# A change to a kernel

A Trainium2 kernel in raw Bass for eight cores. Each change is traced through the code before it is run; then its result is given, and at the end why.

## The inputs

From the reference program:

~~~python
kernel_name = 'mk_seq_postln_d1_jaxref_1024_450b25'
~~~

The reference program's inputs, by name, type and shape, before any split over the cores:

~~~text
L0_attn_input_tensor: float32 [8, 4096, 1024]
L0_attn_ln_gamma: float32 [1024]
L0_attn_ln_beta: float32 [1024]
L0_attn_W_in: float32 [1024, 4232]
L0_attn_b_in: float32 [4232]
L0_attn_A_log: float32 [8]
L0_attn_D_skip: float32 [8]
L0_attn_dt_bias: float32 [8]
L0_attn_W_out: float32 [2048, 1024]
L0_attn_b_out: float32 [1024]
L0_ffn_U1: float32 [1024, 256]
L0_ffn_V1: float32 [256, 4096]
L0_ffn_b1: float32 [4096]
L0_ffn_U2: float32 [4096, 256]
L0_ffn_V2: float32 [256, 1024]
L0_ffn_b2: float32 [1024]
~~~

## The kernel

This version passes the check below. Parts that the changes do not touch are left out, as marked.

~~~python
import numpy as np
from contextlib import ExitStack
import concourse.bass as bass
import concourse.mybir as mybir
from concourse.bass import AP
from concourse.bass_utils import run_bass_kernel_spmd
F32 = mybir.dt.float32
I32 = mybir.dt.int32
AF = mybir.ActivationFunctionType
ALU = mybir.AluOpType
D = 1024
SEQ = 4096
HEADS = 8
T = 512
NT = SEQ // T
NC = 4
EPS = 1e-5
RING = 6
WZ, WX, WO, WU2, WU1, WV1, WV2, WP = 0, 16, 32, 48, 56, 58, 66, 68
TZ, TX, TO = WZ, WX, WO
TP = 48
PAIR = {1: 4, 2: 5, 3: 3, 4: 0, 5: 1, 6: 6, 7: 2}
RAW = {1: 0, 2: 2, 6: 3}
COMB = {4: 0, 5: 1, 7: 2, 3: 3}
def build_nc():
    nc = bass.Bass("TRN2", target_bir_lowering=False)
    ctx = ExitStack()
    def din(name, shape):
        return nc.dram_tensor(name, shape, F32, kind="ExternalInput")
    dx = din("x", [SEQ, D])
    dxf = din("xf", [8, 128, SEQ])
    dw = din("wst", [84, 128, 1024])
    dwbc = din("wbc", [128, 8, 128])
    dwdt = din("wdt", [128, 8, 8])
    dbz = din("bz", [128, 16])
    dbx = din("bx", [1, 2048])
# ... lines 37 to 50 left out
    dout = nc.dram_tensor("out", [SEQ, D], F32, kind="ExternalOutput")
    dscr = nc.dram_tensor("scr", [2, 8, T], F32, kind="Internal")
    dwt = nc.dram_tensor("wt", [64, 128, 1024], F32, kind="Internal")
    def sb(name, *shape):
        return ctx.enter_context(nc.sbuf_tensor(name, list(shape), F32))
    uT = [sb("uT0", 128, 8, T), sb("uT1", 128, 8, T)]
    xst = [sb("xst0", 128, 1024), sb("xst1", 128, 1024)]
    r = sb("r", 128, NC, 1024)
    sz = [sb("sz0", 128, 4, T), sb("sz1", 128, 4, T)]
    xs = [sb("xs0", 128, NC, 512), sb("xs1", 128, NC, 512)]
    M = [sb("M0", 128, 2, 2, 384), sb("M1", 128, 2, 2, 384)]
    W = sb("W", 128, 2, 384)
    abc = sb("abc", 128, 2, T)
    S = sb("S", 128, 4608)
    MV = [sb("MV0", 128, T), sb("MV1", 128, T)]
# ... lines 66 to 68 left out
    ring = sb("ring", 128, RING, 1024)
    wbc = sb("wbcS", 128, 8, 128)
    wdt = sb("wdtS", 128, 8, 8)
    PT = sb("PT", 128, 2, T)
    Hs = sb("Hs", 128, 4, T)
# ... lines 74 to 106 left out
    tw = [S[:, i * 2048:(i + 1) * 2048].rearrange("p (a b) -> p a b", a=4) for i in range(2)]
    tw += [uT[1][:, i * 4:(i + 1) * 4, :] for i in range(2)]
    Wf = xst[1]
    Rb, Mb = xst[0][:, 0:512], xst[0][:, 512:1024]
    QT = PT
    PS = ctx.enter_context(nc.psum_tensor("PS", [128, 4096], F32))
    def ps(bank, n=512, off=0, p0=0, pn=128):
        return PS[p0:p0 + pn, bank * 512 + off:bank * 512 + off + n]
    def sem(name):
        return ctx.enter_context(nc.semaphore(name))
    pe_lnb, pe_dt, pe_bc, pe_z, pe_atm, pe_btm, pe_g = (
        sem(n) for n in ("pe_lnb", "pe_dt", "pe_bc", "pe_z", "pe_atm", "pe_btm", "pe_g"))
    pe_t, pe_p, pe_h, pe_q, pe_f, pe_xs, pe_y, pe_hinc, pe_o = (
        sem(n) for n in ("pe_t", "pe_p", "pe_h", "pe_q", "pe_f", "pe_xs", "pe_y", "pe_hinc", "pe_o"))
    pe_zp, pe_xp, pe_op = (sem(n) for n in ("pe_zp", "pe_xp", "pe_op"))
    v_u = sem("v_u")
    v_pro, v_st, v_dg, v_na, v_bc, v_a, v_stk, v_gb = (
        sem(n) for n in ("v_pro", "v_st", "v_dg", "v_na", "v_bc", "v_a", "v_stk", "v_gb"))
    v_x1T, v_e, v_mv, v_m, v_qt, v_xs, v_f, v_out, v_g, v_h, v_o, v_x1 = (
        sem(n) for n in ("v_x1T", "v_e", "v_mv", "v_m", "v_qt", "v_xs", "v_f", "v_out", "v_g", "v_h",
                         "v_o", "v_x1"))
    v_zc, v_xp, v_op, v_s3, v_sy, v_su, v_hp = (
        sem(n) for n in ("v_zc", "v_xp", "v_op", "v_s3", "v_sy", "v_su", "v_hp"))
    s_pro, s_l, s_w, s_z, s_e, s_mv, s_p, s_gelu, s_rm, s_uT, s_zc = (
        sem(n) for n in ("s_pro", "s_l", "s_w", "s_z", "s_e", "s_mv", "s_p", "s_gelu", "s_rm", "s_uT", "s_zc"))
    g_bw, g_b2, g_u, g_tw = (sem(n) for n in ("g_bw", "g_b2", "g_u", "g_tw"))
    d_res, d_out, d_scr, d_r, d_xf, d_abc = (
        sem(n) for n in ("d_res", "d_out", "d_scr", "d_r", "d_xf", "d_abc"))
    d_xst = [sem("d_xst%d" % i) for i in range(2)]
    d_tl, d_ts = ([sem("%s%d" % (n, i)) for i in range(4)] for n in ("d_tl", "d_ts"))
    d_w = [sem("d_w%d" % i) for i in range(RING)]
    d_late, d_xf0 = sem("d_late"), sem("d_xf0")
    d_row = [sem("d_row%d" % i) for i in range(NC)]
    n_res, n_late = 12, 6
    d_ts_all = [16 * (6 + 4)] * 4
    def zbase(j, q):
        return 28 * (j - 1) + 7 * q
    def xbase(j, g):
        return 14 * (j - 1) + 7 * g
    def z_weights(j, q, ns):
        return [((dw, WZ + 4 * q + RAW[n]) if n in RAW else (dwt, TZ + 4 * q + COMB[n]), pe_zp, zbase(j, q) + n)
                for n in ns]
    def o_weights(j, q, ns):
        return [((dw, WO + 4 * q + RAW[n]) if n in RAW else (dwt, TO + 4 * q + COMB[n]), pe_op, zbase(j, q) + n)
                for n in ns]
    def x_weights(j, g, ns):
        out = []
        for n in ns:
            for h in range(2):
                if n in RAW:
                    place = (dw, WX + 8 * g + 4 * h + RAW[n])
                else:
                    place = (dwt, TX + 8 * g + 4 * h + COMB[n])
                out.append((place, pe_xp, xbase(j, g) + n))
        return out
    first, rest = (1, 2, 3, 4), (5, 6, 7)
    stream = []
# ... lines 164 to 170 left out
    n_first = len(stream)
    for j in range(1, NT + 1):
        if j < NT:
            stream += z_weights(j, 0, first + rest)
        stream += [((dw, WU1 + i), pe_p, 2 * j) for i in range(2)]
# ... lines 176 to 180 left out
        stream += [((None, 15), pe_q, 16 * j)]
        if j < NT:
            stream += x_weights(j, 0, (1,))
        stream += [((dw, WV2 + i), pe_f, 4 * j) for i in range(2)]
        if j < NT:
            stream += x_weights(j, 0, first[1:] + rest) + z_weights(j, 1, first + rest)
            stream += o_weights(j, 0, first + rest) + z_weights(j, 2, first + rest)
# ... lines 188 to 194 left out
    def sync_program(e):
        for dst, src in (
            (ident[:], dident.ap()), (ones[:], dones.ap()), (gam[:], dgam.ap()), (bet[:], dbet.ap()),
            (wdt[:], dwdt.ap()), (wbc[:], dwbc.ap()), (bdt[:], dbdt.ap()), (dtb[:], ddtb.ap()),
            (Acol[:], dalog.ap()), (bBs[:], dbB.ap()), (bCs[64:128], dbC.ap()), (bz[:], dbz.ap()),
        ):
            e.dma_start(out=dst, in_=src).then_inc(d_res, 16)
        for n, ((tensor, place), _, _) in enumerate(stream):
# ... lines 203 to 217 left out
                            in_=AP(dwt, (TP + place) * 131072, [[1024, 128], [1, 512]])).then_inc(d_w[n % RING], 16)
                e.dma_start(out=ring[:, n % RING, 512:896],
                            in_=AP(dw, (WP + place) * 131072, [[1024, 128], [1, 384]])).then_inc(d_w[n % RING], 16)
                continue
            e.dma_start(out=ring[:, n % RING], in_=AP(tensor, place * 131072, [[1024, 128], [1, 1024]])).then_inc(
                d_w[n % RING], 16)
        e.wait_ge(d_out, 16 * NC * NT)
    def tensor_program(e):
        taken = 0
        def slot():
            nonlocal taken
            n = taken
            taken += 1
            e.wait_ge(d_w[n % RING], landed[n])
            return ring[:, n % RING]
        def ln_broadcast(j):
            e.wait_ge(v_dg, j + 1)
            if j == 1:
                e.wait_ge(v_h, 2)
            elif j:
                e.wait_ge(v_f, 4 * (j - 1))
            e.matmul(ps(6), ones[:, 0:128], Wf[:, 0:512], start=True, stop=True)
            e.matmul(ps(7), ones[:, 0:128], Wf[:, 512:1024], start=True, stop=True).then_inc(pe_lnb, 1)
        def dt_and_bc(j):
            e.wait_ge(s_uT, 8 * j + 8)
            if j:
                e.wait_ge(v_h, 8 * j)
            for k in range(8):
                mm = e.matmul(ps(6, p0=32 * (k % 4), pn=8), wdt[:, k, :], uT[j % 2][:, k, :], start=(k < 4), stop=(k >= 4))
            mm.then_inc(pe_dt, 1)
            for k in range(8):
                mm = e.matmul(ps(7), wbc[:, k, :], uT[j % 2][:, k, :], start=(k == 0), stop=(k == 7))
            mm.then_inc(pe_bc, 1)
        def z_group(q):
            for i in range(4):
                n = 4 * q + i
                if i % 2 == 0:
                    w = [slot(), slot()]
                if i >= 2 or q == 1:
                    e.wait_ge(s_z, n - 1)
                elif q >= 2:
                    e.wait_ge(v_o, 4 * (q - 2) + 3)
                for k in range(8):
                    o = (k % 4) * 256 + (i % 2) * 128
                    mm = e.matmul(ps(i % 2), w[k // 4][:, o:o + 128], uT[0][:, k, :], start=(k == 0), stop=(k == 7))
                mm.then_inc(pe_z, 1)
        def operand(n, a, combined, k, half):
            if n in (1, 2):
                return a[:, k + half * (n - 1), 0:256]
            if n in (5, 7):
                return a[:, k + (half if n == 7 else 0), 256:512]
            return combined[{4: 0, 3: 1, 6: 2}[n]][:, k, :]
        def z_product(j, q, n):
            a, x = ((0, 2) if q == 3 else (2, 0))
            bank = a if n in (1, 3, 5, 7) else x
            sc, vc = 16 * (j - 1) + 4 * q, 12 * (j - 1) + 3 * q
            if n == 3 and q == 0:
                e.wait_ge(v_su, j)
            if n == 5 and q == 0:
                e.wait_ge(v_s3, j)
            if n >= 3:
                done, count = {3: (s_zc, sc + 1), 4: (v_zc, vc + 1), 5: (s_zc, sc + 2),
                               6: (s_zc, sc + 3), 7: (v_zc, vc + 2)}[n]
                e.wait_ge(done, count)
            elif q == 0 and j == 1:
                e.wait_ge(v_o, 16)
            elif q == 0:
# ... lines 285 to 290 left out
            for i in range(2):
                for k in range(4):
                    mm = e.matmul(ps(bank, 256, i * 256), w[:, k * 256 + i * 128:k * 256 + (i + 1) * 128],
                                  operand(n, uT[j % 2], su, k, 4), start=(n in (1, 2, 4) and i == 0 and k == 0),
                                  stop=(k == 3), skip_group_check=True)
            mm.then_inc(pe_zp, 1)
        def x_product(j, g, n):
            bank = 0 if n in (1, 3, 5, 7) else 2
            if n >= 3:
                e.wait_ge(v_xp, xbase(j, g) + n - 2)
            elif g and n == 1:
                e.wait_ge(v_zc, 12 * (j - 1) + 9)
            elif g:
                e.wait_ge(s_zc, 16 * (j - 1) + 12)
            w = [slot(), slot()]
            for i in range(2):
                for k in range(4):
                    mm = e.matmul(ps(bank + i), operand(n, uT[j % 2], su, k, 4)[:, i * 128:(i + 1) * 128],
                                  w[k // 2][:, (k % 2) * 512:(k % 2 + 1) * 512], start=(n in (1, 2, 4) and k == 0),
                                  stop=(k == 3), skip_group_check=True)
            mm.then_inc(pe_xp, 1)
        def o_product(j, q, n):
# ... lines 313 to 331 left out
            for i in range(2):
                for k in range(2):
                    mm = e.matmul(ps(bank + i), operand(n, sz[q % 2], sy, k, 2)[:, i * 128:(i + 1) * 128],
                                  w[:, k * 512:(k + 1) * 512], start=(n in (1, 2, 4) and k == 0),
                                  stop=(k == 1), skip_group_check=True)
            mm.then_inc(pe_op, 1)
# ... lines 338 to 354 left out
        def ffn(j):
            x1T = uT[j % 2]
            e.wait_ge(v_x1, 4 * j + 4)
            for f in range(8):
                if f >= 4:
                    e.wait_ge(v_x1T, 8 * j + f - 3)
                elif f in (0, 2) and j + 1 < NT:
                    done, count = (v_zc, 12 * j + 3) if f == 0 else (s_zc, 16 * j + 4)
                    e.wait_ge(done, count)
# ... lines 364 to 366 left out
            w = [slot(), slot()]
            if j + 1 < NT:
                e.wait_ge(v_gb, j + 2)
            for mt in range(2):
# ... lines 371 to 377 left out
            def hidden(m):
                if m % 4 == 0:
                    w1[m // 4] = slot()
                if m >= 4:
                    e.wait_ge(s_gelu, 32 * j + m - 3)
                for k in range(2):
                    o = (m % 4) * 256 + k * 128
                    mm = e.matmul(ps(m % 4), w1[m // 4][:, o:o + 128], PT[:, k, :], start=(k == 0), stop=(k == 1))
                mm.then_inc(pe_h, 1)
            def second(p):
                w = slot()
                e.wait_ge(v_hp, 16 * j + p + 1)
                for n in (1, 2, 7, 3, 4, 5, 6):
                    o = PAIR[n] * 128
                    mm = e.matmul(ps(4 + (n - 1) // 2, 256, (n - 1) % 2 * 256), w[:, o:o + 128],
                                  operand(n, Hs[:, 2 * (p % 2):2 * (p % 2) + 2], hp[p % 2], 0, 1)
                                  if n in (1, 2, 5, 7) else hp[p % 2][:, {4: 0, 3: 1, 6: 2}[n], :],
                                  start=(p == 0 and n in (1, 3, 5, 7)), stop=(p == 15), skip_group_check=True)
                mm.then_inc(pe_q, 1)
            hidden(0)
# ... lines 398 to 403 left out
        def ffn_out(j):
            w = [slot(), slot()]
            e.wait_ge(v_qt, j + 1)
            for c in range(NC):
                if c >= 2:
                    e.wait_ge(v_f, 4 * j + c - 1)
                for n2 in range(2):
                    for k2 in range(2):
                        mm = e.matmul(ps(4 + 2 * (c % 2) + n2), QT[:, k2, c * 128:(c + 1) * 128],
                                      w[k2][:, n2 * 512:(n2 + 1) * 512], start=(k2 == 0), stop=(k2 == 1))
                mm.then_inc(pe_f, 1)
        def x_group(q):
            w = [slot(), slot(), slot(), slot()]
            for c in range(NC):
                n = 4 * q + c
                if c >= 2 or q == 1:
                    e.wait_ge(v_xs, n - 1)
                elif q >= 2:
                    e.wait_ge(v_o, 4 * (q - 2) + 4)
                for k in range(8):
                    mm = e.matmul(ps(2 + c % 2), uT[0][:, k, c * 128:(c + 1) * 128],
                                  w[k // 2][:, (k % 2) * 512:(k % 2 + 1) * 512], start=(k == 0), stop=(k == 7))
                mm.then_inc(pe_xs, 1)
        def ssm(j, q, b):
            n = 8 * j + 2 * q + b
            X, m, ts = xs[q % 2], M[q % 2], slice(b * 256, (b + 1) * 256)
            if j:
                e.wait_ge(v_xp, xbase(j, q // 2) + ((2, 7) if q % 2 == 0 else (6, 5))[b])
            else:
                e.wait_ge(v_xs, 4 * q + 2 * b + 2)
            e.wait_ge(v_m, n + 1)
            if n % 8:
                e.wait_ge(v_g, n)
            elif j:
                e.wait_ge(v_f, 4 * j)
            else:
                e.wait_ge(v_gb, 1)
            for hh in range(2):
                for pt in range(2):
                    pc = slice(hh * 256 + pt * 128, hh * 256 + (pt + 1) * 128)
                    e.matmul(ps(4 + hh, 256, pt * 256), X[:, 2 * b, pc], m[:, b, hh, 0:256],
                             start=(pt == 0), stop=False, skip_group_check=True)
                    e.matmul(ps(4 + hh, 128, pt * 256 + 128), X[:, 2 * b + 1, pc], m[:, b, hh, 256:384],
                             start=False, stop=False, skip_group_check=True)
            e.wait_ge(v_mv, 4 * j + q + 1)
            if n:
                e.wait_ge(v_h, n)
            for pt in range(2):
                for hh in range(2):
                    hp = slice(hh * 64, (hh + 1) * 64)
                    mm = e.matmul(ps(4 + hh, 256, pt * 256), hS[hp, q, pt * 128:(pt + 1) * 128], MV[q % 2][hp, ts],
                                  start=False, stop=True, skip_group_check=True)
            mm.then_inc(pe_y, 1)
            e.wait_ge(g_bw, 4 * j + q + 1)
            if j + 1 < NT and b == 0 and q == (0 if j else 1):
                e.wait_ge(s_rm, j + 2)
            for s in range(2):
                for hh in range(2):
                    mm = e.matmul(ps(6, 256, 0, hh * 64, 64), Bw[q % 2][:, 2 * b + s, hh, :],
                                  X[:, 2 * b + s, hh * 256:(hh + 1) * 256], start=(s == 0), stop=(s == 1))
            mm.then_inc(pe_hinc, 1)
        def o_group(q):
            w = [slot(), slot(), slot(), slot()]
            for c in range(NC):
                n = 4 * q + c
                e.wait_ge(v_g, 2 * q + c // 2 + 1)
                if c >= 2 or q == 3:
                    e.wait_ge(v_o, n - 1)
                elif c == 0:
                    e.wait_ge(s_z, 4 * (q + 1) + 4)
                else:
                    e.wait_ge(v_xs, 4 * (q + 1) + 4)
                for n2 in range(2):
                    for kk in range(4):
                        o = (kk % 2) * 512
                        mm = e.matmul(ps(2 * (c % 2) + n2), sz[q % 2][:, kk, c * 128:(c + 1) * 128],
                                      w[kk // 2 * 2 + n2][:, o:o + 512], start=(kk == 0), stop=(kk == 3))
                mm.then_inc(pe_o, 1)
        e.wait_ge(d_res, 16 * n_res)
        ln_broadcast(0)
        dt_and_bc(0)
        z_group(0)
        chain(0)
        x_group(0)
        z_group(1)
        ssm(0, 0, 0)
        x_group(1)
        ssm(0, 0, 1)
        o_group(0)
        z_group(2)
        ln_broadcast(1)
        ssm(0, 1, 0)
        x_group(2)
        ssm(0, 1, 1)
        o_group(1)
        z_group(3)
        ssm(0, 2, 0)
        x_group(3)
        ssm(0, 2, 1)
        ssm(0, 3, 0)
        o_group(2)
        ssm(0, 3, 1)
        o_group(3)
        for j in range(1, NT):
            dt_and_bc(j)
            for n in first + rest:
                z_product(j, 0, n)
            chain(j)
            ffn(j - 1)
            x_product(j, 0, 1)
            ffn_out(j - 1)
            x_product(j, 0, 2)
            x_product(j, 0, 3)
            if j + 1 < NT:
                ln_broadcast(j + 1)
            for n in first[3:] + rest:
                x_product(j, 0, n)
# ... lines 521 to 550 left out
            for n in first + rest:
                o_product(j, 3, n)
        ffn(NT - 1)
        ffn_out(NT - 1)
    def vector_program(e):
        e.memset(hS[:], 0.0)
        e.memset(stk[:], 0.0)
        def rsqrt(cs):
            e.drain()
            e.tensor_scalar(nv[:, cs], mv[:, cs, 1], EPS, None, ALU.add)
            e.drain()
            e.tensor_scalar(rs[:, cs].bitcast(I32), nv[:, cs].bitcast(I32), -0.5, float(0x5F3759DF), ALU.mult, ALU.add)
            e.tensor_scalar_mul(nv[:, cs], nv[:, cs], -0.5)
            e.drain()
            for _ in range(3):
                e.tensor_tensor(nt[:, cs], rs[:, cs], rs[:, cs], ALU.mult)
                e.drain()
                e.tensor_tensor(nt[:, cs], nt[:, cs], nv[:, cs], ALU.mult)
                e.drain()
                e.scalar_tensor_tensor(rs[:, cs], nt[:, cs], 1.5, rs[:, cs], ALU.add, ALU.mult)
                e.drain()
        def ln_rows(c, done):
            e.drain()
            for i in range(2):
                for h in range(2):
                    e.bn_stats(bst[:, c + i, h, :], r[:, c + i, h * 512:(h + 1) * 512])
            e.drain()
            for i in range(2):
                e.bn_aggr(mv[:, c + i, :], bst[:, c + i, :, :].rearrange("p a b -> p (a b)"))
            rsqrt(slice(c, c + 2))
            for i in range(c, c + 2):
                e.tensor_scalar(r[:, i, :], r[:, i, :], mv[:, i, 0:1], rs[:, i:i + 1],
                                ALU.subtract, ALU.mult).then_inc(done, 1)
        def row_stats(j, c):
            if j:
                e.wait_ge(d_xst[c % 2], 16 * (2 * (j - 1) + c // 2 + 1))
                rows = xst[c % 2][:]
            else:
                e.wait_ge(d_row[c], 16)
                rows = r[:, c, :]
            for i in range(2):
                st = e.bn_stats(bst[:, c, i, :], rows[:, i * 512:(i + 1) * 512])
            if j:
                st.then_inc(v_st, 1)
        def row_scales(j):
            e.drain()
            for c in range(NC):
                e.bn_aggr(mv[:, c, :], bst[:, c, :, :].rearrange("p a b -> p (a b)"))
            rsqrt(slice(0, NC))
            e.scalar_tensor_tensor(nm[:], mv[:, :, 0], -1.0, rs[:], ALU.mult, ALU.mult)
            e.drain()
        def row_diagonals(j):
            if j == 0:
                e.wait_ge(d_res, 16 * n_res)
            e.drain()
            for c in range(NC):
                e.tensor_scalar_mul(Wf[:, c * 128:(c + 1) * 128], ident[:], rs[:, c:c + 1])
            for c in range(NC):
                dg = e.tensor_scalar_mul(Wf[:, 512 + c * 128:512 + (c + 1) * 128], ident[:], nm[:, c:c + 1])
            dg.then_inc(v_dg, 1)
        def ln1(j):
            for c in range(NC):
                row_stats(j, c)
            row_scales(j)
            row_diagonals(j)
        def steps(j):
            e.wait_ge(pe_dt, j + 1)
            e.drain()
            e.tensor_scalar(dtx, ps(6, pn=8), bdt[:], None, ALU.add)
            e.drain()
            for g in range(1, 4):
                e.tensor_tensor(dtx, ps(6, p0=32 * g, pn=8), dtx, ALU.add)
                e.drain()
            e.scalar_tensor_tensor(dtn, dtx, -1.0, dtx, ALU.mult, ALU.min).then_inc(v_na, 1)
            e.wait_ge(pe_bc, j + 1)
            e.tensor_scalar(BfT[:], ps(7, p0=0, pn=64), bBs[:], None, ALU.add)
            e.tensor_scalar(C2[64:128, :], ps(7, p0=64, pn=64), bCs[64:128], None, ALU.add)
            e.tensor_scalar(C2[0:64, :], ps(7, p0=64, pn=64), bCs[64:128], None, ALU.add).then_inc(v_bc, 1)
            e.wait_ge(s_l, j + 1)
            e.scalar_tensor_tensor(stk[0:8, :], dtx, 0.0, dtl, ALU.max, ALU.add)
            e.drain()
            e.tensor_scalar(dtn, stk[0:8, :], Acol[:], None, ALU.mult)
            e.drain()
            if j:
                e.wait_ge(d_scr, 16 * j)
            for b in range(2):
                bs = slice(b * 256, (b + 1) * 256)
                sc = e.tensor_tensor_scan(aT[:, bs], dtn[:, bs], ones[0:8], 0.0, ALU.add, ALU.mult)
            sc.then_inc(v_a, 1)
            e.drain()
            e.tensor_copy(stk[32:40, :], aT[:])
            if j:
                z_add(j, 0, 2)
                u = uT[j % 2]
                e.tensor_tensor(u[:, 0:4, 256:512], u[:, 0:4, 0:256], u[:, 0:4, 256:512], ALU.subtract).then_inc(v_s3, 1)
            e.wait_ge(s_w, j + 1)
            e.tensor_tensor(stk[64:72, :], wT, stk[0:8, :], ALU.mult).then_inc(v_stk, 1)
        def columns(j):
            if j == 0:
                e.wait_ge(d_late, 16 * n_late)
            e.wait_ge(pe_btm, j + 1)
            if j:
                e.wait_ge(g_bw, 4 * j)
            e.tensor_copy(Btm[:], ps(4, 256).rearrange("p (a b) -> p a b", a=NC))
            e.wait_ge(pe_g, j + 1)
            e.tensor_tensor(Gm[:, 0, :], ps(7, 384), mask[:], ALU.mult)
            e.tensor_tensor(Gm[:, 1, :], ps(5, 384), mask[:], ALU.mult)
            e.wait_ge(pe_atm, j + 1)
            e.tensor_copy(atm[:], ps(6, 384).rearrange("p (a b) -> p a b", a=NC))
            e.drain().then_inc(v_gb, 1)
# ... lines 661 to 693 left out
        def carries(j, q):
            e.wait_ge(s_mv, 4 * j + q + 1)
            e.tensor_copy(el[q % 2][:], MV[q % 2][:, 255:512:256])
            e.drain()
            e.tensor_tensor(MV[q % 2][:], MV[q % 2][:], C2[:], ALU.mult).then_inc(v_mv, 1)
        def all_masks(j, q):
            differences(j, q)
            carries(j, q)
            masks(j, q, 0)
            masks(j, q, 1)
        def xs_out(j, q, c):
            n = 16 * j + 4 * q + c
            e.wait_ge(pe_xs, n + 1)
            if c == 0 and 4 * j + q >= 2:
                e.wait_ge(pe_hinc, 2 * (4 * j + q) - 2)
            e.tensor_tensor(xs[q % 2][:, c, :], ps(2 + c % 2), bxb[:, q * 512:(q + 1) * 512],
                            ALU.add).then_inc(v_xs, 1)
        def gate(j, q, b):
            n = 8 * j + 2 * q + b
            ts = slice(b * 256, (b + 1) * 256)
            e.wait_ge(pe_y, n + 1)
            e.wait_ge(s_z, 16 * j + 4 * q + 4)
            e.tensor_tensor(sz[q % 2][:, :, ts], PS[:, 2048:3072].rearrange("p (a b) -> p a b", a=4),
                            sz[q % 2][:, :, ts], ALU.mult).then_inc(v_g, 1)
            e.wait_ge(pe_hinc, n + 1)
            e.scalar_tensor_tensor(hS[:, q, :], hS[:, q, :], el[q % 2][:, b:b + 1], ps(6, 256),
                                   ALU.mult, ALU.add).then_inc(v_h, 1)
        def z_add(j, q, n):
            z = sz[q % 2]
            e.wait_ge(pe_zp, zbase(j, q) + n)
            e.wait_ge(s_zc, 16 * (j - 1) + 4 * q + {2: 1, 5: 3, 6: 2}[n])
            a, x = ((0, 2) if q == 3 else (2, 0))
            p = ps(a if n == 5 else x).rearrange("p (a b) -> p a b", a=2)
            dst = {2: z[:, 0:2, 0:256], 5: z[:, 2:4, 256:512], 6: z[:, 2:4, 0:256]}[n]
            e.tensor_tensor(dst, p, dst, ALU.add).then_inc(v_zc, 1)
# ... lines 729 to 742 left out
        def o_sum(j, q, n):
            e.wait_ge(pe_op, zbase(j, q) + n)
            a, x = ((0, 2) if q in (0, 3) else (2, 0))
            bank = a if n in (1, 3, 5, 7) else x
            p = PS[:, bank * 512:(bank + 2) * 512].rearrange("p (a b) -> p a b", a=2)
            c = 2 if n in (4, 5, 7) else 0
            d = 0 if n in (1, 2, 7) else 512
            dst = r[:, c:c + 2, d:d + 512]
            e.drain()
            e.tensor_tensor(dst, p, dst, ALU.add).then_inc(v_op, 1)
        def y_parts(j, q):
            z = sz[q % 2]
            a11, a12, a21, a22 = z[:, 0:2, 0:256], z[:, 2:4, 0:256], z[:, 0:2, 256:512], z[:, 2:4, 256:512]
            if 4 * (j - 1) + q:
                e.wait_ge(pe_op, zbase(j, q) - 1)
            e.drain()
            e.tensor_tensor(sy[0], a21, a22, ALU.add)
            e.drain()
            e.tensor_tensor(sy[1], sy[0], a11, ALU.subtract)
            e.tensor_tensor(a21, a11, a21, ALU.subtract)
            e.drain()
            e.tensor_tensor(sy[2], a12, sy[1], ALU.subtract).then_inc(v_sy, 1)
        def scaled(j, i):
            u = uT[j % 2][:, 2 * i:2 * i + 2, :]
            e.tensor_tensor(u, u, Rb.unsqueeze(1).broadcast_to([128, 2, 512]), ALU.mult)
            e.drain()
            e.tensor_tensor(u, u, Mb.unsqueeze(1).broadcast_to([128, 2, 512]), ALU.add).then_inc(v_u, 1)
        def u_part(j, i):
            u = uT[j % 2]
            if i == 0:
                e.wait_ge(s_uT, 8 * j + 8)
                if j == 1:
                    for w in range(2):
# ... lines 776 to 779 left out
            elif i == 1:
                e.drain()
                e.tensor_tensor(su[1], su[0], u[:, 0:4, 0:256], ALU.subtract)
            else:
                e.drain()
                e.tensor_tensor(su[2], u[:, 4:8, 0:256], su[1], ALU.subtract).then_inc(v_su, 1)
        def residual(j):
            if j:
                e.wait_ge(d_r, 16 * j)
            for c in range(NC):
                e.scalar_tensor_tensor(r[:, c, :], r[:, c, :], 2.0, bob[:], ALU.mult, ALU.add)
            e.drain()
        def o_out(j, q, c):
            e.wait_ge(pe_o, 16 * j + 4 * q + c + 1)
            e.tensor_tensor(r[:, c, :], PS[:, 2 * (c % 2) * 512:2 * (c % 2) * 512 + 1024], r[:, c, :],
                            ALU.add).then_inc(v_o, 1)
        def ffn_sum(j, c):
            e.wait_ge(pe_f, 4 * j + c + 1)
            e.wait_ge(g_b2, 4 * j + c + 1)
            b0 = 2048 + 1024 * (c % 2)
            e.drain()
            e.tensor_tensor(r[:, c, :], PS[:, b0:b0 + 1024], r[:, c, :], ALU.add).then_inc(v_f, 1)
        def x1_copies(j):
            for f in range(8):
                e.wait_ge(pe_t, 8 * j + f + 1)
                e.tensor_copy(uT[j % 2][:, f, :], ps(f % 4)).then_inc(v_x1T, 1)
        def hidden_parts(j, p):
            h, o = Hs[:, 2 * (p % 2):2 * (p % 2) + 2], hp[p % 2]
            a11, a12, a21, a22 = h[:, 0, 0:256], h[:, 1, 0:256], h[:, 0, 256:512], h[:, 1, 256:512]
            e.wait_ge(s_gelu, 32 * j + 2 * p + 2)
            if 16 * j + p >= 2:
                e.wait_ge(pe_q, 16 * j + p - 1)
            e.tensor_tensor(o[:, 0], a21, a22, ALU.add)
            e.drain()
            e.tensor_tensor(o[:, 1], o[:, 0], a11, ALU.subtract)
            e.tensor_tensor(a21, a11, a21, ALU.subtract)
            e.drain()
            e.tensor_tensor(o[:, 2], a12, o[:, 1], ALU.subtract).then_inc(v_hp, 1)
        def q_copies(j):
            e.wait_ge(pe_q, 16 * (j + 1))
            def p(n):
                return ps(4 + (n - 1) // 2, 256, (n - 1) % 2 * 256)
            q11, q12, q21, q22 = QT[:, 0, 0:256], QT[:, 1, 0:256], QT[:, 0, 256:512], QT[:, 1, 256:512]
            e.tensor_copy(q11, p(1))
            e.drain()
            e.tensor_tensor(q12, p(3), q11, ALU.add)
            e.drain()
            e.tensor_tensor(q22, p(5), q12, ALU.add)
            e.tensor_tensor(q11, p(2), q11, ALU.add)
            e.drain()
            e.tensor_tensor(q21, p(7), q22, ALU.add)
            e.tensor_tensor(q12, p(4), q12, ALU.add)
            e.drain()
            e.tensor_tensor(q22, p(4), q22, ALU.add)
            e.tensor_tensor(q12, p(6), q12, ALU.add)
            e.drain().then_inc(v_qt, 1)
        ln1(0)
        e.tensor_add(bdt[:], bdt[:], dtb[:])
        e.wait_ge(s_pro, 1)
        e.tensor_scalar_mul(Acol[:], Acol[:], -1.0)
        e.wait_ge(s_rm, 1)
        e.wait_ge(d_xf0, 16)
        for i in range(1, 4):
            scaled(0, i)
        steps(0)
        columns(0)
        all_masks(0, 0)
        for c in range(NC):
            xs_out(0, 0, c)
        gate(0, 0, 0)
        all_masks(0, 1)
        for c in range(NC):
            xs_out(0, 1, c)
        gate(0, 0, 1)
        residual(0)
        for c in range(NC):
            o_out(0, 0, c)
        ln1(1)
        gate(0, 1, 0)
        all_masks(0, 2)
        for c in range(NC):
# ... lines 861 to 866 left out
        all_masks(0, 3)
        e.wait_ge(s_rm, 2)
        e.wait_ge(d_xf, 16)
        for c in range(NC):
            xs_out(0, 3, c)
            scaled(1, c)
        gate(0, 2, 1)
        gate(0, 3, 0)
# ... lines 875 to 881 left out
        for c in range(NC):
            o_out(0, 3, c)
            if c == 1:
                ln_rows(0, v_x1)
        for j in range(1, NT):
            steps(j)
            ln_rows(2, v_x1)
# ... lines 889 to 901 left out
            for i in range(4):
                hidden_parts(j - 1, 4 + i)
                if j + 1 < NT:
                    row_stats(j + 1, i)
            hidden_parts(j - 1, 8)
            if j + 1 < NT:
                row_scales(j + 1)
            hidden_parts(j - 1, 9)
            if j + 1 < NT:
                row_diagonals(j + 1)
            for p in range(10, 16):
# ... lines 913 to 928 left out
            x_sum(j, 0, 6)
            if j + 1 < NT:
                e.wait_ge(s_rm, j + 2)
                e.wait_ge(d_xf, 16 * (j + 1))
                scaled(j + 1, 0)
                scaled(j + 1, 1)
            x_sum(j, 0, 7)
            if j + 1 < NT:
                scaled(j + 1, 2)
                scaled(j + 1, 3)
            gate(j, 0, 0)
            residual(j)
# ... lines 941 to 979 left out
            for n in first:
                o_sum(j, 2, n)
                if n < 4 and j + 1 < NT:
                    u_part(j + 1, n - 1)
            gate(j, 3, 1)
# ... lines 985 to 993 left out
            o_sum(j, 3, 7)
        j = NT - 1
        ln_rows(2, v_x1)
        x1_copies(j)
        for p in range(16):
            hidden_parts(j, p)
        q_copies(j)
        ffn_sum(j, 0)
        ffn_sum(j, 1)
        ln_rows(0, v_out)
        ffn_sum(j, 2)
        ffn_sum(j, 3)
        ln_rows(2, v_out)
    def scalar_program(e):
        def ln_copies(j):
            e.wait_ge(pe_lnb, j + 1)
            e.activation(Rb, ps(6), AF.Identity)
            e.activation(Mb, ps(7), AF.Identity).then_inc(s_rm, 1)
        def affine(j):
            for f in ((2, 3, 0, 4, 5, 1, 6, 7) if j == 0 else range(8)):
                if j == 0 and f < 2:
                    e.wait_ge(g_u, f + 1)
                else:
                    e.wait_ge(v_u, f // 2 if j == 0 else 4 * j + f // 2)
                e.activation(uT[j % 2][:, f, :], uT[j % 2][:, f, :], AF.Identity, scale=gam[:, f:f + 1],
                             bias=bet[:, f:f + 1]).then_inc(s_uT, 1)
        def silu(q):
            for i in range(4):
                ft = 4 * q + i
                e.wait_ge(pe_z, ft + 1)
                e.activation(sz[q % 2][:, i, :], ps(i % 2), AF.Silu, bias=bz[:, ft:ft + 1]).then_inc(s_z, 1)
        def z_put(j, q, n):
            z = sz[q % 2]
            e.wait_ge(pe_zp, zbase(j, q) + n)
            a, x = ((0, 2) if q == 3 else (2, 0))
            p = ps(x if n == 4 else a).rearrange("p (a b) -> p a b", a=2)
            dst = {1: z[:, 0:2, 0:256], 3: z[:, 2:4, 0:256], 4: z[:, 2:4, 256:512], 7: z[:, 0:2, 256:512]}[n]
            e.activation(dst, p, AF.Identity).then_inc(s_zc, 1)
        def z_silu(j, q):
            e.wait_ge(v_zc, 12 * (j - 1) + 3 * q + 3)
            e.drain()
            for i in range(4):
                ft = 4 * q + i
                z = sz[q % 2][:, i, :]
                e.activation(z, z, AF.Silu, bias=bz[:, ft:ft + 1]).then_inc(s_z, 1)
        def exps(j, q):
            n = 4 * j + q
            e.wait_ge(d_abc, 16 * (n + 1))
            if n >= 2:
                e.wait_ge(pe_y, 2 * n - 2)
            for hh in range(2):
                hp = slice(hh * 64, (hh + 1) * 64)
                mvx = e.activation(MV[q % 2][hp, :], abc[hp, hh, :], AF.Exp)
            mvx.then_inc(s_mv, 1)
            e.wait_ge(v_e, n + 1)
            mf = M[q % 2][:].rearrange("p a b c -> p (a b c)")
            e.activation(mf, mf, AF.Exp).then_inc(s_e, 1)
        def softplus(j):
            e.wait_ge(v_na, j + 1)
            e.activation(dtl, dtn, AF.Exp)
            e.drain()
            e.activation(dtl, dtl, AF.Ln, bias=ones[64:72, 0:1]).then_inc(s_l, 1)
        def step_weights(j):
            e.wait_ge(v_a, j + 1)
            for b in range(2):
                bs = slice(b * 256, (b + 1) * 256)
                wx = e.activation(wT[:, bs], aT[:, bs], AF.Exp, scale=-1.0, bias=aT[:, b * 256 + 255:b * 256 + 256])
            wx.then_inc(s_w, 1)
        def hidden(j):
            for mt in range(2):
                e.wait_ge(pe_p, 2 * j + mt + 1)
                e.activation(PT[:, mt, :], ps(4 + mt), AF.Identity).then_inc(s_p, 1)
            for m in range(32):
                n = 32 * j + m
                e.wait_ge(pe_h, n + 1)
                if n >= 4:
                    e.wait_ge(pe_q, n // 2 - 1)
                e.activation(Hs[:, m % 4], ps(m % 4), AF.Gelu_apprx_tanh, bias=b1[:, m:m + 1]).then_inc(s_gelu, 1)
        e.dma_start(out=uT[0][:], in_=AP(dxf, 0, [[SEQ, 128], [128 * SEQ, 8], [1, T]])).then_inc(d_xf0, 16)
        e.wait_ge(d_res, 16 * n_res)
        e.activation(Acol[:], Acol[:], AF.Exp).then_inc(s_pro, 1)
        ln_copies(0)
        affine(0)
        softplus(0)
        step_weights(0)
        silu(0)
        exps(0, 0)
        silu(1)
        exps(0, 1)
        silu(2)
        ln_copies(1)
        exps(0, 2)
        silu(3)
        exps(0, 3)
        affine(1)
        for j in range(1, NT):
            softplus(j)
            z_put(j, 0, 1)
            step_weights(j)
            for n in (3, 4, 7):
                z_put(j, 0, n)
            z_silu(j, 0)
            exps(j, 0)
            hidden(j - 1)
            exps(j, 1)
            if j + 1 < NT:
                ln_copies(j + 1)
            for n in (1, 3, 4, 7):
                z_put(j, 1, n)
            z_silu(j, 1)
            for n in (1, 3, 4, 7):
                z_put(j, 2, n)
            z_silu(j, 2)
            if j + 1 < NT:
                affine(j + 1)
            exps(j, 2)
            exps(j, 3)
            for n in (1, 3, 4, 7):
                z_put(j, 3, n)
            z_silu(j, 3)
        hidden(NT - 1)
    def gpsimd_program(e):
        def load_rows(j, c):
            if c < 2:
                if j > 1:
                    e.wait_ge(v_st, 4 * (j - 2) + c + 3)
                    e.wait_ge(v_u, 4 * (j - 1) + 3)
                else:
                    e.wait_ge(g_u, 2)
                    e.wait_ge(v_u, 3)
                e.wait_ge(pe_lnb, j)
            elif c >= 2:
                e.wait_ge(v_st, 4 * (j - 1) + c - 1)
            e.dma_start(out=xst[c % 2][:], in_=AP(dx, (j * T + c * 128) * D, [[D, 128], [1, D]])).then_inc(
                d_xst[c % 2], 16)
        def load_features(j):
            if j >= 2:
                e.wait_ge(pe_p, 2 * (j - 1))
            else:
                for i in range(2, 4):
                    e.wait_ge(d_ts[i], d_ts_all[i])
            e.dma_start(out=uT[j % 2][:], in_=AP(dxf, j * T, [[SEQ, 128], [128 * SEQ, 8], [1, T]])).then_inc(d_xf, 16)
        def scaled():
            e.wait_ge(s_rm, 1)
            e.wait_ge(d_xf0, 16)
            for f in range(2):
                e.tensor_tensor(uT[0][:, f, :], uT[0][:, f, :], Rb, ALU.mult)
            e.drain()
            for f in range(2):
                e.tensor_tensor(uT[0][:, f, :], uT[0][:, f, :], Mb, ALU.add).then_inc(g_u, 1)
        def spread(j, q):
            n = 4 * j + q
            if n:
                e.wait_ge(v_e, n)
                e.wait_ge(s_mv, n)
            e.dma_start(out=abc[:], in_=AP(dscr, (j % 2) * 8 * T + 2 * q * T, [[0, 128], [T, 2], [1, T]])).then_inc(
                d_abc, 16)
        def weighted_b(j, q):
            n = 4 * j + q
            if q == 0:
                e.wait_ge(v_gb, j + 1)
            if n >= 2:
                e.wait_ge(pe_hinc, 2 * n - 2)
            for c in range(NC):
                for hh in range(2):
                    h = 64 + 2 * q + hh
                    bw = e.tensor_scalar(Bw[q % 2][:, c, hh, :], Btm[:, c, :], atm[:, c, h:h + 1], None, ALU.mult)
            bw.then_inc(g_bw, 1)
        def parts(i):
            place = 4 * (i // 2) * 131072 + i % 2 * 512
            raw = AP(dw, place, [[1024, 128], [131072, 4], [1, 512]])
            if i < 24:
                return raw, [AP(dwt, place, [[1024, 128], [131072, 4], [1, 512]])]
            return raw, [AP(dwt, (TP + 4 * (i - 24)) * 131072 + c * 128, [[1024, 128], [131072, 4], [1, 128]])
                         for c in range(4)]
        def load_part(i):
            if i >= 4:
                e.wait_ge(d_ts[i % 4], 16 * (i // 4))
            e.dma_start(out=tw[i % 4], in_=parts(i)[0]).then_inc(d_tl[i % 4], 16)
        def combine(i):
            t = tw[i % 4]
            if i + 2 < 28:
                load_part(i + 2)
            e.wait_ge(d_tl[i % 4], 16 * (i // 4 + 1))
            e.tensor_tensor(t[:, 0], t[:, 1], t[:, 0], ALU.subtract)
            e.tensor_tensor(t[:, 1], t[:, 3], t[:, 1], ALU.subtract)
            e.drain()
            e.tensor_tensor(t[:, 3], t[:, 3], t[:, 0], ALU.subtract)
            e.drain()
            e.tensor_tensor(t[:, 2], t[:, 2], t[:, 3], ALU.subtract).then_inc(g_tw, 1)
            e.wait_ge(g_tw, i + 1)
            stores = parts(i)[1]
            for c, out in enumerate(stores):
                src = t if len(stores) == 1 else t[:, c].rearrange("p (a b) -> p a b", a=4)
                e.dma_start(out=out, in_=src).then_inc(d_ts[i % 4], 16)
        def spread_first(j):
            e.wait_ge(v_a, j + 1)
            e.dma_start(out=dscr.ap()[j % 2], in_=aT[:]).then_inc(d_scr, 16)
            e.wait_ge(d_scr, 16 * (j + 1))
            spread(j, 0)
        def store(j):
            for c in range(NC):
                e.wait_ge(v_out, 4 * j + c + 1)
                e.dma_start(out=AP(dout, (j * T + c * 128) * D, [[D, 128], [1, D]]), in_=r[:, c, :]).then_inc(d_out, 16)
        def load_residual(j):
            e.wait_ge(d_out, 16 * NC * j)
            e.dma_start(out=r[:], in_=AP(dx, j * T * D, [[D, 128], [128 * D, NC], [1, D]])).then_inc(d_r, 16)
        def add_b2(j):
            e.wait_ge(pe_t, 8 * (j + 1))
            for c in range(NC):
                e.tensor_tensor(r[:, c, :], r[:, c, :], b2b[:], ALU.add).then_inc(g_b2, 1)
        for c in range(NC):
            e.dma_start(out=r[:, c, :], in_=AP(dx, c * 128 * D, [[D, 128], [1, D]])).then_inc(d_row[c], 16)
        scaled()
        load_part(0)
        load_part(1)
        spread_first(0)
        weighted_b(0, 0)
        spread(0, 1)
        load_rows(1, 0)
        load_rows(1, 1)
        weighted_b(0, 1)
        for i in range(0, 8):
            combine(i)
        spread(0, 2)
        for i in range(8, 15):
            combine(i)
        load_rows(1, 2)
        load_rows(1, 3)
        weighted_b(0, 2)
        for i in range(15, 28):
            combine(i)
        load_features(1)
        spread(0, 3)
        weighted_b(0, 3)
        for j in range(1, NT):
            spread_first(j)
            weighted_b(j, 0)
            spread(j, 1)
            add_b2(j - 1)
            if j + 1 < NT:
                load_features(j + 1)
                for c in range(NC):
                    load_rows(j + 1, c)
            weighted_b(j, 1)
            spread(j, 2)
            store(j - 1)
            load_residual(j)
            weighted_b(j, 2)
            spread(j, 3)
            weighted_b(j, 3)
        add_b2(NT - 1)
        store(NT - 1)
    with nc.Block("mamba_ffn", no_gpsimd_drain=True) as B:
        B.tensor(tensor_program)
# ... lines 1249 to 1252 left out
    ctx.close()
    return nc
def _prep_shared(L0_attn_W_in, L0_attn_b_in, L0_attn_A_log, L0_attn_D_skip,
                 L0_attn_dt_bias, L0_attn_W_out, L0_attn_b_out, L0_attn_ln_gamma,
# ... lines 1257 to 1273 left out
    m["wst"] = c(np.concatenate([wz, wx, wo, u2, u1, v1, v2, wp], axis=0))
    m["wbc"] = c(W[:, 4096:4224].reshape(8, 128, 128).transpose(1, 0, 2))
    m["wdt"] = c(W[:, 4224:4232].reshape(8, 128, 8).transpose(1, 0, 2))
    m["bz"] = c(b[0:2048].reshape(16, 128).T)
    m["bx"] = c(b[2048:4096].reshape(1, 2048))
# ... lines 1279 to 1292 left out
    m["onesc"] = np.ones((128, 256), np.float32)
    return m
def kernel(L0_attn_input_tensor, L0_attn_ln_gamma, L0_attn_ln_beta, L0_attn_W_in,
           L0_attn_b_in, L0_attn_A_log, L0_attn_D_skip, L0_attn_dt_bias,
# ... lines 1297 to 1312 left out
    out = np.stack([np.asarray(r["out"], np.float32) for r in res.results])
    return out
~~~

## The check

Each version is built for the chip and then run in the instruction-level simulator with its race detector on. The run must end, and the outputs must be finite and agree with the reference within bounds. A version can fail by a data race, a semaphore race, a deadlock, NaN or inf, wrong values, a read of memory that it has not written, or a refusal by the build. The simulator fills memory that was never written with NaN and refuses most reads of bytes that still belong to an earlier tile.

## Change 1, to the kernel above

~~~diff
--- before.py
+++ after.py
@@ -129,7 +129,7 @@
         sem(n) for n in ("v_zc", "v_xp", "v_op", "v_s3", "v_sy", "v_su", "v_hp"))
     s_pro, s_l, s_w, s_z, s_e, s_mv, s_p, s_gelu, s_rm, s_uT, s_zc = (
         sem(n) for n in ("s_pro", "s_l", "s_w", "s_z", "s_e", "s_mv", "s_p", "s_gelu", "s_rm", "s_uT", "s_zc"))
-    g_bw, g_b2, g_u, g_tw = (sem(n) for n in ("g_bw", "g_b2", "g_u", "g_tw"))
+    g_bw, g_b2, g_tw = (sem(n) for n in ("g_bw", "g_b2", "g_tw"))
     d_res, d_out, d_scr, d_r, d_xf, d_abc = (
         sem(n) for n in ("d_res", "d_out", "d_scr", "d_r", "d_xf", "d_abc"))
     d_xst = [sem("d_xst%d" % i) for i in range(2)]
@@ -233,15 +233,22 @@
         def ln_broadcast(j):
             e.wait_ge(v_dg, j + 1)
             if j == 1:
-                e.wait_ge(v_h, 2)
+                e.wait_ge(v_h, 3)
             elif j:
                 e.wait_ge(v_f, 4 * (j - 1))
             e.matmul(ps(6), ones[:, 0:128], Wf[:, 0:512], start=True, stop=True)
             e.matmul(ps(7), ones[:, 0:128], Wf[:, 512:1024], start=True, stop=True).then_inc(pe_lnb, 1)
         def dt_and_bc(j):
+            if j == 0:
+                for k in range(8):
+                    e.wait_ge(s_uT, k + 1)
+                    dt = e.matmul(ps(6, p0=32 * (k % 4), pn=8), wdt[:, k, :], uT[0][:, k, :], start=(k < 4), stop=(k >= 4))
+                    bc = e.matmul(ps(7), wbc[:, k, :], uT[0][:, k, :], start=(k == 0), stop=(k == 7))
+                dt.then_inc(pe_dt, 1)
+                bc.then_inc(pe_bc, 1)
+                return
             e.wait_ge(s_uT, 8 * j + 8)
-            if j:
-                e.wait_ge(v_h, 8 * j)
+            e.wait_ge(v_h, 8 * j)
             for k in range(8):
                 mm = e.matmul(ps(6, p0=32 * (k % 4), pn=8), wdt[:, k, :], uT[j % 2][:, k, :], start=(k < 4), stop=(k >= 4))
             mm.then_inc(pe_dt, 1)
@@ -455,7 +462,7 @@
                                   start=False, stop=True, skip_group_check=True)
             mm.then_inc(pe_y, 1)
             e.wait_ge(g_bw, 4 * j + q + 1)
-            if j + 1 < NT and b == 0 and q == (0 if j else 1):
+            if j + 1 < NT and (q, b) == ((0, 0) if j else (1, 1)):
                 e.wait_ge(s_rm, j + 2)
             for s in range(2):
                 for hh in range(2):
@@ -491,9 +498,9 @@
         ssm(0, 0, 1)
         o_group(0)
         z_group(2)
-        ln_broadcast(1)
         ssm(0, 1, 0)
         x_group(2)
+        ln_broadcast(1)
         ssm(0, 1, 1)
         o_group(1)
         z_group(3)
@@ -839,7 +846,7 @@
         e.tensor_scalar_mul(Acol[:], Acol[:], -1.0)
         e.wait_ge(s_rm, 1)
         e.wait_ge(d_xf0, 16)
-        for i in range(1, 4):
+        for i in range(4):
             scaled(0, i)
         steps(0)
         columns(0)
@@ -1010,11 +1017,8 @@
             e.activation(Rb, ps(6), AF.Identity)
             e.activation(Mb, ps(7), AF.Identity).then_inc(s_rm, 1)
         def affine(j):
-            for f in ((2, 3, 0, 4, 5, 1, 6, 7) if j == 0 else range(8)):
-                if j == 0 and f < 2:
-                    e.wait_ge(g_u, f + 1)
-                else:
-                    e.wait_ge(v_u, f // 2 if j == 0 else 4 * j + f // 2)
+            for f in range(8):
+                e.wait_ge(v_u, 4 * j + f // 2 + 1)
                 e.activation(uT[j % 2][:, f, :], uT[j % 2][:, f, :], AF.Identity, scale=gam[:, f:f + 1],
                              bias=bet[:, f:f + 1]).then_inc(s_uT, 1)
         def silu(q):
@@ -1117,10 +1121,7 @@
             if c < 2:
                 if j > 1:
                     e.wait_ge(v_st, 4 * (j - 2) + c + 3)
-                    e.wait_ge(v_u, 4 * (j - 1) + 3)
-                else:
-                    e.wait_ge(g_u, 2)
-                    e.wait_ge(v_u, 3)
+                e.wait_ge(v_u, 4 * j)
                 e.wait_ge(pe_lnb, j)
             elif c >= 2:
                 e.wait_ge(v_st, 4 * (j - 1) + c - 1)
@@ -1133,14 +1134,6 @@
                 for i in range(2, 4):
                     e.wait_ge(d_ts[i], d_ts_all[i])
             e.dma_start(out=uT[j % 2][:], in_=AP(dxf, j * T, [[SEQ, 128], [128 * SEQ, 8], [1, T]])).then_inc(d_xf, 16)
-        def scaled():
-            e.wait_ge(s_rm, 1)
-            e.wait_ge(d_xf0, 16)
-            for f in range(2):
-                e.tensor_tensor(uT[0][:, f, :], uT[0][:, f, :], Rb, ALU.mult)
-            e.drain()
-            for f in range(2):
-                e.tensor_tensor(uT[0][:, f, :], uT[0][:, f, :], Mb, ALU.add).then_inc(g_u, 1)
         def spread(j, q):
             n = 4 * j + q
             if n:
@@ -1176,12 +1169,12 @@
                 load_part(i + 2)
             e.wait_ge(d_tl[i % 4], 16 * (i // 4 + 1))
             e.tensor_tensor(t[:, 0], t[:, 1], t[:, 0], ALU.subtract)
-            e.tensor_tensor(t[:, 1], t[:, 3], t[:, 1], ALU.subtract)
-            e.drain()
-            e.tensor_tensor(t[:, 3], t[:, 3], t[:, 0], ALU.subtract)
-            e.drain()
+            e.tensor_tensor(t[:, 1], t[:, 3], t[:, 1], ALU.subtract).then_inc(g_tw, 1)
+            e.wait_ge(g_tw, 3 * i + 1)
+            e.tensor_tensor(t[:, 3], t[:, 3], t[:, 0], ALU.subtract).then_inc(g_tw, 1)
+            e.wait_ge(g_tw, 3 * i + 2)
             e.tensor_tensor(t[:, 2], t[:, 2], t[:, 3], ALU.subtract).then_inc(g_tw, 1)
-            e.wait_ge(g_tw, i + 1)
+            e.wait_ge(g_tw, 3 * i + 3)
             stores = parts(i)[1]
             for c, out in enumerate(stores):
                 src = t if len(stores) == 1 else t[:, c].rearrange("p (a b) -> p a b", a=4)
@@ -1204,7 +1197,6 @@
                 e.tensor_tensor(r[:, c, :], r[:, c, :], b2b[:], ALU.add).then_inc(g_b2, 1)
         for c in range(NC):
             e.dma_start(out=r[:, c, :], in_=AP(dx, c * 128 * D, [[D, 128], [1, D]])).then_inc(d_row[c], 16)
-        scaled()
         load_part(0)
         load_part(1)
         spread_first(0)
@@ -1213,15 +1205,15 @@
         load_rows(1, 0)
         load_rows(1, 1)
         weighted_b(0, 1)
-        for i in range(0, 8):
+        for i in range(0, 12):
             combine(i)
         spread(0, 2)
-        for i in range(8, 15):
+        for i in range(12, 18):
             combine(i)
         load_rows(1, 2)
         load_rows(1, 3)
         weighted_b(0, 2)
-        for i in range(15, 28):
+        for i in range(18, 28):
             combine(i)
         load_features(1)
         spread(0, 3)
~~~

### Trace

1. The diff, hunk by hunk.
 - Semaphore list: `g_u` is dropped.
 - `ln_broadcast`: for j == 1 the wait goes from `v_h` 2 to 3 (banks 6 and 7).
 - `dt_and_bc`: j == 0 gets its own loop, one `s_uT` wait per k, alternating banks 6 and 7, then `pe_dt` and `pe_bc`.
 - `ssm`: the `s_rm` wait for j = 0 moves from (q, b) = (1, 0) to (1, 1).
 - Tensor order: `ln_broadcast(1)` moves from before `ssm(0, 1, 0)` to after `x_group(2)`.
 - Vector: `scaled(0, i)` now runs for i = 0..3.
 - Scalar `affine`: natural order of f, wait `4 * j + f // 2 + 1` on `v_u`.
 - `load_rows`: `v_u` count becomes `4 * j`; the `g_u` wait goes.
 - GpSimd `scaled` and its call are removed, with waits on `s_rm` 1 and `d_xf0` 16.
 - `combine`: drains become waits on `g_tw`, three increments per call.
 - GpSimd order: combine splits become 0..11, 12..17, 18..27.

2. The `v_u` counts. `scaled(0, 0..3)` gives 1..4, and each later block adds four. `affine(0)` waits 1,1,2,2,3,3,4,4, and f = 0 needs uT[0][:, 0:2], which i = 0 writes. `affine(1)` at f = 0 waits 5, the first of block 1; f = 7 waits 8. The last block, j = 7, waits 29..32. `load_rows(1, 0)` waits 4, so every reader of Rb and Mb for block 0 is done. For j = 7 it waits 28, which block 6 supplies. The Vector `scaled(0, 0)` stands behind `e.wait_ge(s_rm, 1)` and `e.wait_ge(d_xf0, 16)`. These counts agree.

3. Does removing the GpSimd `scaled` expose a later GpSimd access? `load_part(0)` and `load_part(1)` now issue at once, writing tw[0] and tw[1], columns 0..4095 of S. No printed early instruction names S. The Rb and Mb overwrite by `load_rows(1, 0)` is held by `v_u` 4, and the Wf overwrite by `pe_lnb` 1. `spread_first(0)` waits `v_a` 1. Aliases of S in the left-out lines stay unjudged.

4. `dt_and_bc(0)`. At k = 0 it waits `s_uT` 1, and f = 0 is the first activation in the new order; at k = 7 it waits 8. `ln_copies(0)` precedes `affine(0)` on ScalarE, so its reads of banks 6 and 7 come before the first increment that releases the matmuls. Bank 6 has four quadrants, each with one start (k < 4) and one stop (k >= 4). Bank 7 has start at k = 0. The Trainium skill's PSUM page says a first matmul clears bits only within its bank and the quadrants written, so alternating banks 6 and 7 does not disturb either sum. `dt` and `bc` are the k = 7 matmuls, and matmuls complete in program order. The sums are sound.

5. `combine`. For i = 0: the second operation raises `g_tw` to 1, wait 1; the third raises it to 2, wait 2; the fourth to 3, wait 3, then the store. For i = 27 the waits are 82, 83, 84. Could the first operation's write of t[:, 0] be incomplete when the third reads it? The increment sits on the second operation. The skill's GPSIMD material gives FIFO per Q7 core and completion only when all eight cores are done, and each core serves its own partitions, so the second's completion covers the first.

6. The GpSimd split. `spread(0, 2)` after combine 11 waits `v_e` 2 and `s_mv` 2, both from q = 0 and 1. `load_rows(1, 2)` after combine 17 waits `v_st` 1, from `ln1(1)`'s first row, whose data `load_rows(1, 0)` brought. Combine's own waits are on `d_tl`, `d_ts` and `g_tw`, fed by its own DMAs and operations. No cycle here.

7. Bank safety of the moved `ln_broadcast(1)`. It waits `v_h` 3, so `gate(0, 1, 0)` (n = 2) has finished reading bank 6. The next bank 6 writer, the state matmul of `ssm(0, 1, 1)`, waits `s_rm` 2, matching the moved condition. Bank 7 is next written by `dt_and_bc(1)`, behind `s_uT` 16, after `ln_copies(1)`. No bank is shared unsafely.

8. Liveness of the same move. The Tensor order is now `ssm(0, 1, 0)`, `x_group(2)`, `ln_broadcast(1)`. Can `x_group(2)` finish before `ln_broadcast(1)` has run? For c = 0 and 1 it waits `v_o` 4, met by `o_out(0, 0, 3)`. For c = 2, n = 10, and `if c >= 2 or q == 1: e.wait_ge(v_xs, n - 1)` asks `v_xs` 9.
 The xs_out calls for q = 0 and q = 1 give 8. The ninth is `xs_out(0, 2, 0)`, absent from the printed Vector program up to `gate(0, 1, 0)`, `all_masks(0, 2)`; it can only come in the loop after that, whose body is left out.

9. What `all_masks(0, 2)` needs. It calls `carries(0, 2)`, which has `e.wait_ge(s_mv, 4 * j + q + 1)` = 3. Only `exps` increments `s_mv`, once a call, so the third increment is `exps(0, 2)`. The Scalar program, which the diff leaves alone at this place, runs `silu(2)`, `ln_copies(1)`, `exps(0, 2)` in that order. `ln_copies(1)` begins with `e.wait_ge(pe_lnb, 2)`, and the second `pe_lnb` increment is that of `ln_broadcast(1)`.
 The ring is therefore: TensorE in `x_group(2)` at c = 2 waits `v_xs` 9; VectorE in `carries(0, 2)` waits `s_mv` 3; ScalarE in `ln_copies(1)` waits `pe_lnb` 2; TensorE issues that only after `x_group(2)`.

10. Could anything break the ring? Each engine takes its own waits in program order. In the old order `ln_broadcast(1)` came before `x_group(2)`, so `pe_lnb` 2 came without `v_xs` 9. The left-out `differences` could only add waits before `carries`; it cannot supply an increment of `s_mv`, since the s_ semaphore is raised by `exps`. `v_xs` likewise has its printed increment only in `xs_out`.

11. Weighing. The `v_u` renumbering, the split dt/bc loop, the `g_tw` chain and the bank 6 guard all hold. The moved `ln_broadcast(1)` closes a three-engine wait cycle in the first block, independent of timing and of any left-out line. No race met earlier was found. The forecast is a hang while block 0 is in progress.

Verdict before the run: it deadlocks (chance of passing: 3 in 100).

### Result

The version deadlocked.

~~~text
DeadlockException: Deadlock detected!
simulate(): machine quiescent with 5 timeline(s) still parked — deadlock:
  Core 0: ACT waits for PE, PE waits for DVE, DVE waits for ACT.
  Core 0: ACT is stuck at I-15729 (EventSemaphore, just before kernel.py:1017): pe_lnb (Sem100) is 1 and must be >= 2. PE I-435 (Matmult, kernel.py:240) would add 1, but comes 21 instructions after I-414, where PE is stuck; 6 more instructions would add to it.
  Core 0: PE is stuck at I-414 (EventSemaphore, just before kernel.py:431): v_xs (Sem133) is 8 and must be >= 9. DVE I-9589 (TensorTensor, kernel.py:716) would add 1, but comes 31 instructions after I-9558, where DVE is stuck; 7 more instructions would add to it.
  Core 0: DVE is stuck at I-9558 (EventSemaphore, just before kernel.py:703): s_mv (Sem152) is 2 and must be >= 3. ACT I-15735 (Activation, kernel.py:1050) would add 1, but comes 6 instructions after I-15729, where ACT is stuck; 29 more instructions would add to it.
  Core 0: PL is stuck at I-19526 (EventSemaphore, just before kernel.py:1142): s_mv (Sem152) is 2 and must be >= 3. ACT I-15735 (Activation, kernel.py:1050) would add 1, but comes 6 instructions after I-15729, where ACT is stuck; 29 more instructions would add to it.
  Core 0: SP is stuck at I-17361 (EventSemaphore, just before kernel.py:222): pe_xs (Sem112) is 10 and must be >= 12. PE I-422 (Matmult, kernel.py:431) would add 1, but comes 8 instructions after I-414, where PE is stuck; 5 more instructions would add to it.
~~~

## Trying a fix

Step 9 names this ring: PE at `v_xs` 8 of 9, DVE at `s_mv` 2 of 3, ACT at `pe_lnb` 1 of 2. Putting `exps(0, 2)` before `ln_copies(1)` cuts it and keeps the moved `ln_broadcast(1)`; PL and SP only follow. Later blocks already use this order.

~~~diff
--- before.py
+++ after.py
@@ -1086,6 +1086,6 @@
         exps(0, 1)
         silu(2)
+        exps(0, 2)
         ln_copies(1)
-        exps(0, 2)
         silu(3)
         exps(0, 3)
~~~

`exps(0, 2)` needs `d_abc` 48, `pe_y` 2 and `v_e` 3, none of which needs `pe_lnb` 2, so `s_mv` 3 frees `carries(0, 2)` and likely `v_xs` 9. `ln_copies(1)` still raises `s_rm` 2 before the bank 6 write of `ssm(0, 1, 1)`. No count changes. The risk is a race that the deadlock hid, in the left-out aliases of `S` or in the new `g_tw` chain. Chance of passing: 86 in 100.

The patched version passed the check.

The run confirms that the new ScalarE order ends the deadlock and that no race lay behind it in the check; a chip was not tried. The patch cures the fault and keeps the change whole. It takes nothing from `ln_copies(1)`: with the moved `ln_broadcast(1)`, `pe_lnb` 2 already stands behind `v_xs` 9, and so behind the `s_mv` 3 of `exps(0, 2)`. "Later blocks already use this order" is false: they run `exps(j, 1)`, `ln_copies(j + 1)`, then `exps(j, 2)`. Moving `ln_broadcast(1)` to just before `x_group(2)` is another place, untested.

## Why change 1 failed

The deciding rule comes from the code: each engine meets its waits in program order. Before the change `ln_broadcast(1)` stood ahead of `x_group(2)`, so the copies on ScalarE did not depend on that group's later waits. A chip would hang too (not run); the Trainium skill's page on debugging hangs names unsatisfiable semaphore waits as a cause.

The trace in hindsight. The forecast was right, and by the real cause. Steps 8 and 9 decided it, and both hold.

Recounted: `v_u` waits 1 to 4 for block 0 and 29 to 32 for block 7; `g_tw` 82, 83 and 84 at i = 27; n = 10 at c = 2.

Step 8 placed `xs_out(0, 2, 0)` in a loop whose body is left out. The message agrees: it puts the next `v_xs` increment past the stuck DVE instruction. Step 3 left the aliases of `S` in left-out lines open. The deadlock does not settle that, but the patched version has the same early `load_part` calls and passed.

To carry over. When a producer is moved later in one engine's program, follow the counts it now stands behind through the other engines, and check that none of them needs an instruction queued after the consumer of that same producer.
